# Pacing of the TensorE clock-keeping matmuls in the routing loop and ahead of the expert layers

A Trainium2 kernel in raw Bass, reviewed for correctness before it was run.

## The reference

~~~python
import numpy as np
import jax
import jax.numpy as jnp
def _softmax(x, axis=-1):
    return jax.nn.softmax(x, axis=axis)
def _gelu(x):
    return jax.nn.gelu(x, approximate=True)
def _silu(x):
    return jax.nn.silu(x)
def _sigmoid(x):
    return jax.nn.sigmoid(x)
def _layernorm(x, axis=-1, eps=1e-05):
    m = jnp.mean(x, axis=axis, keepdims=True)
    v = jnp.var(x, axis=axis, keepdims=True)
    return (x - m) / jnp.sqrt(v + eps)
def _scatter_add(tgt, idx, src, axis=0):
    return tgt.at[idx].add(src)
def _segment_sum(src, seg, n):
    return jax.ops.segment_sum(src, seg, n)
kernel_name = 'mk_gps_d1_gnn_r32_007abe'
def setup_inputs(seed: int=0):
    np.random.seed(seed)
    _w = jnp.asarray
    def _rec_inputs():
        import jax
        import jax.numpy as jnp
        _gk = jax.random.key(seed)
        x = -0.0002117 + 1 * jax.random.normal(jax.random.fold_in(_gk, 1), (3125, 256), jnp.float32)
        _s = jax.random.randint(jax.random.fold_in(_gk, 2), (25000,), 0, 3125, jnp.int32)
        _d = jax.random.randint(jax.random.fold_in(_gk, 3), (25000,), 0, 3125, jnp.int32)
        _loop = jnp.arange(3125, dtype=jnp.int32)
        src = jnp.concatenate([_s, _d, _loop])
        dst = jnp.concatenate([_d, _s, _loop])
        _o = jnp.argsort(dst, stable=True)
        src = src[_o]
        dst = dst[_o]
        return (x, src, dst)
    x, src, dst = _rec_inputs()
    def _L0_gnn_setup():
        import jax, jax.numpy as jnp
        import numpy as np
        N_NODES = 3125
        N_EDGES = 100000
        D = 256
        key = jax.random.key(seed)
        ks = jax.random.split(key, 6)
        x = jax.random.normal(ks[0], (N_NODES, D), dtype=jnp.float32)
        edge_src = jax.random.randint(ks[1], (N_EDGES,), 0, N_NODES, dtype=jnp.int32)
        edge_dst = jax.random.randint(ks[2], (N_EDGES,), 0, N_NODES, dtype=jnp.int32)
        w = jnp.ones((1,), dtype=jnp.float32) * 3.0
        W1 = jax.random.normal(ks[3], (64, D), dtype=jnp.float32) * 0.05
        W2 = jax.random.normal(ks[4], (32, 64), dtype=jnp.float32) * 0.1
        W3 = jax.random.normal(ks[5], (D, 32), dtype=jnp.float32) * 0.1
        return {'x': x, 'edge_src': edge_src, 'edge_dst': edge_dst, 'w': w, 'W1': W1, 'W2': W2, 'W3': W3}
    _L0_gnn_all = _L0_gnn_setup()
    _L0_gnn_in = {k: v for k, v in _L0_gnn_all.items() if k in ('w', 'W1', 'W2', 'W3')}
    del _L0_gnn_all
    def _L0_mix_setup():
        import jax, jax.numpy as jnp
        import numpy as np
        NUM_HEADS = 8
        key = jax.random.key(seed)
        ks = jax.random.split(key, 5)
        B, N, C = (8, 512, 256)
        x = jax.random.normal(ks[0], (B, N, C), dtype=jnp.float32)
        Wq = jax.random.normal(ks[1], (C, C), dtype=jnp.float32) * 0.02
        Wkv = jax.random.normal(ks[2], (2 * C, C), dtype=jnp.float32) * 0.02
        Wproj = jax.random.normal(ks[3], (C, C), dtype=jnp.float32) * 0.02
        bproj = jnp.zeros((C,), dtype=jnp.float32)
        return {'x': x, 'Wq': Wq, 'Wkv': Wkv, 'Wproj': Wproj, 'bproj': bproj}
    _L0_mix_all = _L0_mix_setup()
    _L0_mix_in = {k: v for k, v in _L0_mix_all.items() if k in ('Wq', 'Wkv', 'Wproj', 'bproj')}
    del _L0_mix_all
    def _L0_ffn_setup():
        import jax, jax.numpy as jnp
        import numpy as np
        NUM_EXPERTS = 8
        TOP_K = 2
        B, S, D = (8, 256, 256)
        def _moe(tokens, router_w, w1, b1, w2, b2):
            N = tokens.shape[0]
            E = router_w.shape[0]
            logits = tokens.astype(jnp.float32) @ router_w.astype(jnp.float32).T
            probs = jax.nn.softmax(logits, axis=-1)
            rw, re = jax.lax.top_k(probs, TOP_K)
            if TOP_K > 1:
                rw = rw / jnp.maximum(rw.sum(-1, keepdims=True), 1e-12)
            rw = rw.astype(tokens.dtype)
            combine = jnp.zeros((N, E), tokens.dtype).at[jnp.arange(N)[:, None], re].set(rw)
            out = tokens
            for e in range(E):
                h = jax.nn.gelu(tokens @ w1[e] + b1[e], approximate=False)
                y = h @ w2[e] + b2[e]
                out = out + combine[:, e:e + 1] * y
            return out
        key = jax.random.key(seed)
        ks = jax.random.split(key, 4)
        scale = 1.0 / np.sqrt(D).astype(np.float32)
        return {'input_embeddings': jax.random.normal(ks[0], (B, S, D), jnp.float32), 'router_w': jax.random.normal(ks[1], (NUM_EXPERTS, D), jnp.float32) * scale, 'w1': jax.random.normal(ks[2], (NUM_EXPERTS, D, D), jnp.float32) * scale, 'b1': jnp.zeros((NUM_EXPERTS, D), jnp.float32), 'w2': jax.random.normal(ks[3], (NUM_EXPERTS, D, D), jnp.float32) * scale, 'b2': jnp.zeros((NUM_EXPERTS, D), jnp.float32)}
    _L0_ffn_all = _L0_ffn_setup()
    _L0_ffn_in = {k: v for k, v in _L0_ffn_all.items() if k in ('router_w', 'w1', 'b1', 'w2', 'b2')}
    del _L0_ffn_all
    return {'x': x, 'src': src, 'dst': dst, 'L0_gnn_w': _L0_gnn_in['w'], 'L0_gnn_W1': _L0_gnn_in['W1'], 'L0_gnn_W2': _L0_gnn_in['W2'], 'L0_gnn_W3': _L0_gnn_in['W3'], 'L0_mix_Wq': _L0_mix_in['Wq'], 'L0_mix_Wkv': _L0_mix_in['Wkv'], 'L0_mix_Wproj': _L0_mix_in['Wproj'], 'L0_mix_bproj': _L0_mix_in['bproj'], 'L0_ffn_router_w': _L0_ffn_in['router_w'], 'L0_ffn_w1': _L0_ffn_in['w1'], 'L0_ffn_b1': _L0_ffn_in['b1'], 'L0_ffn_w2': _L0_ffn_in['w2'], 'L0_ffn_b2': _L0_ffn_in['b2']}
def reference(x, src, dst, L0_gnn_w, L0_gnn_W1, L0_gnn_W2, L0_gnn_W3, L0_mix_Wq, L0_mix_Wkv, L0_mix_Wproj, L0_mix_bproj, L0_ffn_router_w, L0_ffn_w1, L0_ffn_b1, L0_ffn_w2, L0_ffn_b2):
    import jax
    import jax.numpy as jnp
    def _L0_gnn_ref(x, edge_src, edge_dst, w, W1, W2, W3):
        import jax, jax.numpy as jnp
        import numpy as np
        N_NODES = 3125
        N_EDGES = 100000
        D = 256
        agg = jax.ops.segment_sum(x[edge_dst], edge_src, num_segments=N_NODES)
        y = agg + w * x
        h = jax.nn.relu(jnp.einsum('nd,hd->nh', y, W1))
        h = jax.nn.relu(jnp.einsum('nh,gh->ng', h, W2))
        h = jax.nn.relu(jnp.einsum('ng,og->no', h, W3))
        return h + x
    def _L0_mix_ref(x, Wq, Wkv, Wproj, bproj):
        import jax, jax.numpy as jnp
        import numpy as np
        NUM_HEADS = 8
        B, N, C = x.shape
        h = NUM_HEADS
        d = C // h
        q = jnp.einsum('bnc,oc->bno', x, Wq).reshape(B, N, h, d).transpose(0, 2, 1, 3)
        kv = jnp.einsum('bnc,oc->bno', x, Wkv).reshape(B, N, 2, h, d)
        k = kv[:, :, 0].transpose(0, 2, 1, 3)
        v = kv[:, :, 1].transpose(0, 2, 1, 3)
        q = jax.nn.elu(q) + 1.0
        k = jax.nn.elu(k) + 1.0
        k_sum = k.sum(axis=2)
        D_inv = 1.0 / jnp.maximum(jnp.einsum('bhnd,bhd->bhn', q, k_sum), 1e-06)
        context = jnp.einsum('bhnd,bhne->bhde', k, v)
        attn = jnp.einsum('bhnd,bhde->bhne', q, context) * D_inv[..., None]
        out = attn.transpose(0, 2, 1, 3).reshape(B, N, C)
        out = jnp.einsum('bnc,oc->bno', out, Wproj) + bproj
        return out
    def _L0_ffn_ref(input_embeddings, router_w, w1, b1, w2, b2):
        import jax, jax.numpy as jnp
        import numpy as np
        NUM_EXPERTS = 8
        TOP_K = 2
        B, S, D = (8, 256, 256)
        def _moe(tokens, router_w, w1, b1, w2, b2):
            N = tokens.shape[0]
            E = router_w.shape[0]
            logits = tokens.astype(jnp.float32) @ router_w.astype(jnp.float32).T
            probs = jax.nn.softmax(logits, axis=-1)
            rw, re = jax.lax.top_k(probs, TOP_K)
            if TOP_K > 1:
                rw = rw / jnp.maximum(rw.sum(-1, keepdims=True), 1e-12)
            rw = rw.astype(tokens.dtype)
            combine = jnp.zeros((N, E), tokens.dtype).at[jnp.arange(N)[:, None], re].set(rw)
            out = tokens
            for e in range(E):
                h = jax.nn.gelu(tokens @ w1[e] + b1[e], approximate=False)
                y = h @ w2[e] + b2[e]
                out = out + combine[:, e:e + 1] * y
            return out
        b, s, d = input_embeddings.shape
        tokens = input_embeddings.reshape(b * s, d)
        return _moe(tokens, router_w, w1, b1, w2, b2).reshape(b, s, d)
    xn = _layernorm(x, axis=-1)
    x = x + _L0_gnn_ref(xn, src, dst, L0_gnn_w, L0_gnn_W1, L0_gnn_W2, L0_gnn_W3) + _L0_mix_ref(xn[None], L0_mix_Wq, L0_mix_Wkv, L0_mix_Wproj, L0_mix_bproj)[0]
    x = x + _L0_ffn_ref(_layernorm(x, axis=-1)[None], L0_ffn_router_w, L0_ffn_w1, L0_ffn_b1, L0_ffn_w2, L0_ffn_b2)[0]
    return x
_drawn_inputs = setup_inputs
def setup_inputs(seed=0):
    import zlib
    import numpy as np
    out = dict(_drawn_inputs(seed))
    spreads = {'L0_mix_bproj': (0.0, 0.1), 'L0_ffn_b1': (0.0, 0.497), 'L0_ffn_b2': (0.0, 0.336)}
    factors = {'L0_mix_Wq': 8.0, 'L0_mix_Wkv': 8.0, 'L0_mix_Wproj': 8.0}
    for name, (base, spread) in spreads.items():
        noise = np.random.default_rng([zlib.crc32(name.encode()), seed]).standard_normal(out[name].shape)
        drawn = base * np.exp(spread * noise) if base else spread * noise
        out[name] = jnp.asarray(drawn.astype(out[name].dtype))
    for name, factor in factors.items():
        out[name] = (out[name] * factor).astype(out[name].dtype)
    return out
~~~

## The kernel before

This version passed the check below.

Parts that the change does not touch are left out, as marked.

~~~python
from contextlib import ExitStack
import concourse.bass as bass
import concourse.mybir as mybir
from concourse.alu_op_type import AluOpType as ALU
F32, F16, BF16 = mybir.dt.float32, mybir.dt.float16, mybir.dt.bfloat16
F32R = mybir.dt.float32r
I32, U32 = mybir.dt.int32, mybir.dt.uint32
ACT = mybir.ActivationFunctionType
AX_X = mybir.AxisListType.X
N, D = 3125, 256
NE = 53125
TP = 125
NT = N // TP
J = 5
G = NT // J
EC = NE // TP
P = 128
H1, H2 = 64, 32
NX = 8
HD = 32
NH = D // HD
EPS = 1e-5
MAGIC = 12582912.0
CB = 2 * TP
ROW = D + 6
PART, WIDE = ROW, ROW + D
TOKEN, NEXT, W_LOW, W_HIGH, MEAN, SPAN = range(D, D + 6)
W = 5
NG = N // W
NB = NG // TP
GT = TP // W
CODE = 16384
KW = 126
BLOCKS = [(0, 4), (4, 8), (8, 12), (12, 16), (16, 20), (20, 24), (24, 25)]
NBLK = len(BLOCKS)
MC = 31
ROUT = [(0, 3), (3, 8), (8, 13), (13, 17), (17, 22), (22, 25)]
NR = len(ROUT)
NOW = 17
LATE = NT - NOW
BLOCK = 4
NOW_PAIRS = [((0, 4), (8, 12)), ((4, 8), (12, 16))]
UNITS = 3 * NT
BEHIND = 3
EARLY_COUNTS = {21: (0,), 22: (1, 2), 23: (3, 4), 24: (5, 6)}
XB = 8
NCH = 2 * MC
CAP = 27 * TP
FRONT = 2 * TP
NULLS = MC - -(-N // P)
RR = NX * CAP + NULLS * P
NOWHERE = 65536.0
# ... lines 53 to 56 left out
def build(nc, a, out):
    ztab = nc.dram_tensor("ztab", (N, 3 * H1), BF16, kind="Internal").ap()
    codes = nc.dram_tensor("codes", (NE, 1), F32, kind="Internal").ap()
    xs = nc.dram_tensor("xs", (RR + (P - TP) * NT, ROW), F32, kind="Internal").ap()
    xs_next = nc.dram_tensor("xs_next", (RR, WIDE), F32, kind="Internal").ap()
    with ExitStack() as ctx:
        def sb(name, shape, dt=F32):
            return ctx.enter_context(nc.sbuf_tensor(name, shape, dt))
        def sem(name):
            return ctx.enter_context(nc.semaphore(name))
        bank = [ctx.enter_context(nc.psum_tensor(f"bank{i}", [P, 512], F32)) for i in range(8)]
        agg = bank[0:3]
        lg_ps = bank[3]
        m0, m1, h0, h1 = bank[4:8]
        y0, y1, spare = bank[0:3]
        spread_ps, mix_ps = h0, h1
        ctx_ps = (lg_ps[:, CTX0:CTX0 + D + 1], spare[:, 0:D + 1])
        setup_ps = m1
        den_ps = h0[0:TP, CB:CB + NH]
        xt_ps, hid_ps, y_ps = (y0, y1), (m0, m1), (h0, h1)
        class Region:
            def __init__(self, name, words):
# ... lines 79 to 95 left out
        HOME = LATE * P // 2
# ... lines 97 to 153 left out
        WROW = 4 * D + 2
# ... lines 155 to 298 left out
        span_done, top_done, slot_known = sem("span_done"), sem("top_done"), sem("slot_known")
        sent, landed, spare_rows = sem("sent"), sem("landed"), sem("spare_rows")
        xch_in = [sem(f"xch_in{s}") for s in range(XB)]
        added = [sem(f"added{s}") for s in range(XB)]
# ... lines 303 to 345 left out
        def count_bank(n):
            return m1 if n < NBLK else (m0, m1)[(n - NBLK) % 2]
        block = ctx.enter_context(nc.Block())
        @block.sync
        def _(sp):
# ... lines 351 to 426 left out
            sp.wait_ge(nulls_stored, (2 + 2 * NX) * 16)
            sp.wait_ge(sent, NT * 16)
            for c in range(NCH):
                load_chunk(c)
# ... lines 431 to 433 left out
        def _(pool):
# ... lines 435 to 566 left out
            def send(t):
                nc.gpsimd.indirect_dma_start(xs, bass.IndirectOffsetOnAxis(slot_i[:, t, 0:1], 0),
                                             rows[:, t, :], None).then_inc(sent, 16)
            pool.wait_ge(spare_rows, 16)
            for g, (lo, hi) in enumerate(ROUT):
# ... lines 572 to 598 left out
        def _(act):
# ... lines 600 to 606 left out
            def copy_transposed(t):
                act.wait_ge(t1_ready, t + 1)
                if t >= 2:
                    act.wait_ge(q_ready, t - 1)
                nc.scalar.copy(xnT[:, t % 2, :, :], m0[:, 0:CB].rearrange("p (k n) -> p k n", k=2)
                               ).then_inc(t1_copied, 1)
            def read_projections(t):
# ... lines 614 to 656 left out
            act.wait_ge(g2_ready, 1)
            nc.scalar.activation(h2_at(0, 3)[0:64], ps_at(m0, 0, 3)[0:64], ACT.Relu)
            nc.scalar.activation(h2_at(0, 2)[64:96], ps_at(m0, 0, 2)[64:96], ACT.Relu).then_inc(h2_act, 1)
            def late_first():
                act.wait_ge(agg_ready, 2)
                nc.scalar.activation(h1T[:, 2 * BLOCK * TP:3 * BLOCK * TP], agg[2][:, 0:BLOCK * TP], ACT.Relu
                                     ).then_inc(h1_done, 1)
            def late_second():
                act.wait_ge(g2_ready, 4)
                nc.scalar.activation(h2_at(7, 10)[0:64], ps_at(spare, 0, 3)[0:64], ACT.Relu)
                nc.scalar.activation(h2_at(7, 10, 2)[64:96], ps_at(spare, 0, 3, 2)[64:96], ACT.Relu).then_inc(h2_act, 1)
            def token_scale(g):
                lo, hi = ROUT[g]
# ... lines 670 to 683 left out
            def copy_tokens(g):
# ... lines 685 to 689 left out
                if g == 0:
                    act.wait_ge(late_in[0], (NT + 1) // 2 * 16)
                    act.wait_ge(late_in[1], NT // 2 * 16)
                for k, ps in enumerate((m0, m1)):
                    nc.scalar.copy(tkT[:, g % 2, k, 0:wide], ps[:, 0:wide]).then_inc(tkT_done, 1)
                if n == J:
# ... lines 696 to 1145 left out
        def _(pe):
            def zero(ps, start):
                w = ps.shape[-1]
                return nc.tensor.matmul(ps, zeros[:, 0:ps.shape[0]], zeros[:, 0:w], start=start, stop=not start,
                                        skip_group_check=True)
            def keep_clock(ps, n):
                for _ in range(n):
                    nc.tensor.matmul(ps[:], ones16[:], zeros[:], start=True, stop=True)
            pe.wait_ge(pool_set, 1)
            def transpose(t):
# ... lines 1156 to 1158 left out
                for k in range(2):
                    last = nc.tensor.transpose(m0[:, k * TP:(k + 1) * TP],
                                               xn[:, t % 4, k * P:(k + 1) * P], ident[0:TP, 0:TP])
                last.then_inc(t1_ready, 1)
# ... lines 1163 to 1260 left out
                                         later[t][0:TP, lo:lo + BLOCK, 0:TP], start=False, stop=False,
                                         skip_group_check=True)
            def denominators(t):
                for c in range(2):
                    last = nc.tensor.matmul(den_ps[:, 0:NH], qp_all[:, t, c * TP:(c + 1) * TP], ksum_of[:, c, :],
                                            start=(c == 0), stop=(c == 1))
                return last
            def spread(t):
                pe.wait_ge(widened, t + 1)
                if t >= 1:
                    pe.wait_ge(qn_done, t)
                for c in range(2):
                    last = nc.tensor.transpose(spread_ps[:, c * TP:(c + 1) * TP], wide[:, t % 2, c * P:(c + 1) * P],
                                               ident[0:TP, 0:TP])
                if t + 1 < NT:
                    last = denominators(t + 1)
                last.then_inc(den_spread, 1)
            def attend(t):
                pe.wait_ge(qn_done, t + 1)
                if t >= 1:
                    pe.wait_ge(mix_added, t)
                for c in range(2):
                    last = nc.tensor.matmul(mix_ps[0:TP, 0:D], qn[:, t % 2, c * TP:(c + 1) * TP], mout[:, c, :],
                                            start=(c == 0), stop=(c == 1))
                last.then_inc(mix_ready, 1)
            pe.wait_ge(k_read, NT)
            pe.wait_ge(z_copied, NT)
            for ps in agg[0:2]:
                zero(ps[:], True)
            pe.wait_ge(q_read, NT)
            for i in range(NBLK):
                count_chunks(NBLK + i)
                if i == 2:
                    pe.wait_ge(ctx_copied, 1)
                    for c in range(2):
                        for k in range(2):
                            at = (2 * c + k) * P
                            last = nc.tensor.transpose(mix_ps[:, at:at + P], keyed[:, c, k * P:(k + 1) * P], ident[:])
                    last.then_inc(ctx_turned, 1)
                    zero(agg[2][:], True)
                if i == 4:
                    pe.wait_ge(ksum_done, 1)
                    denominators(0).then_inc(den_ready, 1)
            pe.wait_ge(ctx_back, 1)
            for c in range(2):
                for k in range(2):
                    e = H1 + D + c * P
                    last = nc.tensor.matmul(mix_ps[:, c * P:(c + 1) * P], wzkv[:, k, e:e + P],
                                            mout[:, c, k * P:(k + 1) * P], start=(k == 0), stop=(k == 1))
            last.then_inc(heads_ready, 1)
            spread(0)
            for t in range(1, NT):
                for i in range(NBLK):
                    if t + 1 < NT:
                        count_chunks(NBLK * (t + 1) + i)
                    if t == 1 and i == 2:
                        pe.wait_ge(mix_in, 32)
                        pe.wait_ge(heads_masked, 1)
                        for c in range(2):
                            last = nc.tensor.matmul(mix_ps[:, c * D:(c + 1) * D], mctx[:, c, :], wp[:, c, :],
                                                    start=True, stop=True)
                        last.then_inc(mout_ready, 1)
                    if i == (4 if t == 1 else 0):
                        spread(t)
                    if 2 <= i < 5:
                        add_up(t - 1, i - 2)
                    if t == 1 and i == 6:
                        pe.wait_ge(mout_done, 1)
                    if i == 6:
                        attend(t - 1)
            add_later(0, 12)
            for i in range(3):
                add_up(NT - 1, i)
            with pe.If(pe.value_load(spill[0:1, 0:1], min_val=0, max_val=1) > 0):
                with pe.Fori(0, EC) as c:
                    pe.wait_ge(spill_ready, c + 1)
                    for part in range(3):
                        for lo, hi in (*NOW_PAIRS[0], *NOW_PAIRS[1], (NOW - 1, NOW), (NOW, NOW + BLOCK), (NOW + BLOCK, NT)):
                            last = nc.tensor.matmul(sum_out(lo, hi - lo), spill_rows[:, part, :],
                                                    spill_rhs[:, lo * TP:hi * TP], start=False, stop=False,
                                                    skip_group_check=True)
                    last.then_inc(spill_summed, 1)
            for ps in agg[0:2]:
                zero(ps[:, 0:BLOCK * TP], False)
            zero(lg_ps[:, 0:TP], False).then_inc(agg_ready, 1)
            attend(NT - 1)
            add_later(12, 15)
            pe.wait_ge(adj_done, NBLK * NT)
            def graph2(ps, tiles, first):
                for t in tiles:
                    half, end = rows_of(t)
                    q, at = quad_of(t)
                    last = nc.tensor.matmul(ps[q, (at - first) * TP:(at - first + 1) * TP], w2g[half:end, :],
                                            h1T[half:end, column(t):column(t) + TP], start=True, stop=True)
                return last
            pe.wait_ge(h1_done, 1)
            pe.wait_ge(h1_dve, 1)
            graph2(m0, range(0, 8), 0).then_inc(g2_ready, 1)
            graph2(h0, range(16, 17), 6)
            graph2(m1, range(8, 16), 3).then_inc(g2_ready, 1)
            add_later(15, 18)
            def graph2_late():
                pe.wait_ge(h1_done, 2)
                graph2(spare, range(NOW, NOW + BLOCK), 7).then_inc(g2_ready, 1)
                pe.wait_ge(g2_ready, 3)
                graph2(spare, range(NOW + BLOCK, NT), 7).then_inc(g2_ready, 1)
            def graph3(g):
                lo, hi = ROUT[g]
                if g < 2:
                    pe.wait_ge(h2_act, 1)
                elif g < 4:
                    pe.wait_ge(h2_dve, 1)
                else:
                    pe.wait_ge(h2_act, 2)
                if g >= 1:
                    pe.wait_ge(x2_done, lo)
                for t in range(lo, hi):
                    if t == extra_of(g) and g >= 2:
                        pe.wait_ge(lg_read, g - 1)
                    q, at = quad_of(t)
                    nc.tensor.matmul(by_token(t), h2T[q, at * TP:(at + 1) * TP], w3g[q, :],
                                     start=True, stop=True).then_inc(g3_ready, 1)
            def transpose_tokens(g, units):
                lo, hi = ROUT[g]
                if g == 0:
                    pe.wait_ge(h2_act, 1)
                    pe.wait_ge(h2_dve, 1)
                else:
                    pe.wait_ge(tkT_done, copies_to(g))
                for j in range(hi - lo):
                    pe.wait_ge(tk_done, lo + j + 1)
                    for k in range(2):
                        ps = (m0, m1)[k][:, j * TP:(j + 1) * TP] if j < 4 else h0[:, k * TP:(k + 1) * TP]
                        last = nc.tensor.transpose(ps, xb[:, lo + j, k * P:(k + 1) * P], ident[0:TP, 0:TP])
                    if j in (3, hi - lo - 1):
                        last.then_inc(t3_ready, 1)
                    elif units:
                        add_later(units + j, units + j + 1)
                    else:
                        nc.tensor.matmul(h0[:, P * 2:P * 4], ones16[:], zeros[:, 0:P * 2], start=True, stop=True)
            def logits(g):
                pe.wait_ge(tkT_done, copies_to(g + 1))
                if g == 0:
                    pe.wait_ge(ffn_in, 16)
                else:
                    pe.wait_ge(lg_read, g)
                if g + 1 < NR:
                    pe.wait_ge(x2_done, ROUT[g + 1][1])
                for j in range(ROUT[g][1] - ROUT[g][0]):
                    for k in range(2):
                        last = nc.tensor.matmul(lg_ps[0:TP, j * NX:(j + 1) * NX], tkT[:, g % 2, k, j * TP:(j + 1) * TP],
                                                rw[:, k, :], start=(k == 0), stop=(k == 1))
                last.then_inc(lg_ready, 1)
            def positions(g):
                lo, hi = ROUT[g]
                n = 2 * NX
                pe.wait_ge(oh_done, g + 1)
                if g >= 1:
                    pe.wait_ge(pos_read, g)
                for t in range(lo, hi):
                    later = oh[:, t, :, :].rearrange("p (a r) x -> p a (r x)", a=1).to_broadcast([TP, NT - t, n])
                    nc.tensor.matmul(pos_from(t + 1, NT + 1).rearrange("p (j n) -> p j n", n=n),
                                     ones16[0:TP, 0:TP], later, start=False, stop=(t == NT - 1), skip_group_check=True)
                nc.tensor.matmul(pos_from(lo, hi), before[:], oh[:, lo:hi].rearrange("p j r x -> p (j r x)"),
                                 start=False, stop=True, skip_group_check=True).then_inc(pos_ready, 1)
            graph3(0)
            add_later(18, 24)
            graph3(1)
            add_later(24, 33)
            transpose_tokens(0, 0)
            pe.wait_ge(cum_done, 1)
            pe.wait_ge(mix_added, NT)
            nc.tensor.matmul(pos_from(0, NT + 1).rearrange("p (j n) -> p j n", n=2 * NX), ones16[0:TP, 0:TP],
                             cum[:].rearrange("p (a n) -> p a n", a=1).to_broadcast([TP, NT + 1, 2 * NX]),
                             start=True, stop=False, skip_group_check=True)
            add_later(33, 39)
            logits(0)
            graph3(2)
            add_later(39, 45)
            transpose_tokens(1, 45)
            positions(0)
            add_later(48, 57)
            logits(1)
            graph3(3)
            add_later(57, 63)
            transpose_tokens(2, 63)
            positions(1)
            add_later(66, UNITS)
            zero(spare[:, 0:BLOCK * TP], False).then_inc(agg_ready, 1)
            logits(2)
            graph2_late()
            for g in range(2, NR):
                if g + 1 < NR:
                    transpose_tokens(g + 1, 0)
                if g + 2 < NR:
                    graph3(g + 2)
                positions(g)
                if g + 1 < NR:
                    keep_clock(spare, 3)
                    logits(g + 1)
            def turn_rows(c):
                pe.wait_ge(xch_in[c % XB], (c // XB + 1) * 16)
                if c >= 2:
                    pe.wait_ge(xT_done, c - 1)
                for k in range(2):
                    last = nc.tensor.transpose(xt_ps[c % 2][:, k * P:(k + 1) * P], xch[:, c % XB, k * P:(k + 1) * P],
                                               ident[:])
                last.then_inc(xt_ready, 1)
            def first_layer(c):
                pe.wait_ge(xT_done, c + 1)
                pe.wait_ge(w_copied, c + 1)
                if c >= 2:
                    pe.wait_ge(gelu_done, c - 1)
                for f in range(2):
                    for k in range(2):
                        last = nc.tensor.matmul(hid_ps[c % 2][:, f * P:(f + 1) * P],
                                                wc[:, c % 3, k * D + f * P:k * D + (f + 1) * P],
                                                xT[:, c % 2, k * P:(k + 1) * P], start=(k == 0), stop=(k == 1))
                last.then_inc(hid_ready, 1)
            def second_layer(c):
                pe.wait_ge(gelu_done, c + 1)
                if c >= 2:
                    pe.wait_ge(ys_done, c - 1)
                nc.tensor.matmul(y_ps[c % 2][:, 0:D], ones16[:], b2c[:, c % 3, :], start=True, stop=False)
                for f in range(2):
                    last = nc.tensor.matmul(y_ps[c % 2][:, 0:D], hT[:, c % 2, f * P:(f + 1) * P],
                                            wc[:, c % 3, (2 + f) * D:(3 + f) * D], start=False, stop=(f == 1))
                last.then_inc(y_ready, 1)
            pe.wait_ge(tkT_done, copies_to(NR))
            keep_clock(m0, 22)
            pe.wait_ge(pos_read, NR)
            pe.wait_ge(x2_done, NT)
            pe.wait_ge(table_done, 1)
            keep_clock(m0, 8)
            turn_rows(0)
            turn_rows(1)
            first_layer(0)
            for c in range(NCH):
                if c + 2 < NCH:
                    turn_rows(c + 2)
                if c + 1 < NCH:
                    first_layer(c + 1)
                second_layer(c)
def kernel(**inputs):
    import numpy as np
    import concourse.bacc as bacc
    from concourse.bass_utils import run_bass_kernel_spmd
    g = {k: np.asarray(v) for k, v in inputs.items()}
    arrays = {
        "x": g["x"], "src": g["src"], "dst": g["dst"], "w": g["L0_gnn_w"],
        "W1T": g["L0_gnn_W1"].T, "W2T": g["L0_gnn_W2"].T, "W3T": g["L0_gnn_W3"].T,
        "WqT": g["L0_mix_Wq"].T, "WkvT": g["L0_mix_Wkv"].T, "WpT": g["L0_mix_Wproj"].T,
        "bp": g["L0_mix_bproj"], "rT": g["L0_ffn_router_w"].T,
        "w1": g["L0_ffn_w1"], "w2": g["L0_ffn_w2"], "b2": g["L0_ffn_b2"],
        "b1T": g["L0_ffn_b1"].reshape(NX * 2, P).T,
    }
    arrays = {k: np.ascontiguousarray(v) for k, v in arrays.items()}
    nc = bacc.Bacc("TRN2", target_bir_lowering=False, num_devices=1)
    a = {k: nc.dram_tensor(f"in_{k}", v.shape, mybir.dt.from_np(v.dtype), kind="ExternalInput").ap()
         for k, v in arrays.items()}
    out = nc.dram_tensor("out", (N, D), F32, kind="ExternalOutput").ap()
    build(nc, a, out)
    r = run_bass_kernel_spmd(nc, [{f"in_{k}": v for k, v in arrays.items()}], core_ids=[0])
    return r.results[0]["out"]
~~~

## The change

The change keeps the PE array busy in two stretches where it would otherwise idle and drop to half clock. In the routing loop, eight more dummy matmuls into `spare` follow each `logits(g + 1)`. Before the expert phase, one burst of 22 dummy matmuls is replaced by 12, then seven bursts of 5 released as the last row scatters finish on `sent`, and the burst of 8 before `turn_rows(0)` is replaced by 14. No computed value is meant to change.

~~~diff
--- before.py
+++ after.py
@@ -1457,8 +1457,9 @@
                 positions(g)
                 if g + 1 < NR:
                     keep_clock(spare, 3)
                     logits(g + 1)
+                    keep_clock(spare, 8)
             def turn_rows(c):
                 pe.wait_ge(xch_in[c % XB], (c // XB + 1) * 16)
                 if c >= 2:
                     pe.wait_ge(xT_done, c - 1)
@@ -1486,13 +1487,16 @@
                     last = nc.tensor.matmul(y_ps[c % 2][:, 0:D], hT[:, c % 2, f * P:(f + 1) * P],
                                             wc[:, c % 3, (2 + f) * D:(3 + f) * D], start=False, stop=(f == 1))
                 last.then_inc(y_ready, 1)
             pe.wait_ge(tkT_done, copies_to(NR))
-            keep_clock(m0, 22)
+            keep_clock(m0, 12)
+            for left in range(6, -1, -1):
+                pe.wait_ge(sent, (NT - left) * 16)
+                keep_clock(m0, 5)
             pe.wait_ge(pos_read, NR)
             pe.wait_ge(x2_done, NT)
             pe.wait_ge(table_done, 1)
-            keep_clock(m0, 8)
+            keep_clock(m0, 14)
             turn_rows(0)
             turn_rows(1)
             first_layer(0)
             for c in range(NCH):
~~~

## The check

The check is the build for the chip, then a run in the instruction-level simulator with its race detector on. The run must end, and the outputs must be finite and agree with the reference within bounds. The ways it can end:

A. it passes
B. a data race: two accesses to the same memory (SBUF, PSUM or DRAM) that nothing orders, a PSUM bank conflict among them
C. a semaphore race: a wait that different increments can meet, or an increment or clear that is not ordered with a wait and can change what the wait sees
D. deadlock or hang: instructions wait on each other for ever, whether the build finds the cycle, the simulator stops, or the run times out
E. NaN or inf turns up in an output or on the way
F. wrong values: finite, but they differ from the reference by more than the check allows
G. a read of memory that was never written or still holds another tile's data, or an access out of bounds
H. the build refuses the kernel: no space, an operand or instruction that the hardware rules do not allow, or a check of the builder such as low-precision accumulation
I. the chip stops the program with an error

## The review, before the run

The change adds only dummy matmuls and seven waits on PE. The risks are a dummy write landing on live PSUM, a wait that never ends, and a wait whose meaning is not fixed.

**`spare` (bank 2).** `keep_clock` overwrites all 512 columns with `start=True`.
- The live data there are the late sums and then the `graph2_late` output, which ACT reads in `late_second`.
- At g=2, `graph3(4)` waits `h2_act` 2. That wait precedes the existing `keep_clock(spare, 3)`, so the bank is already dead at that point.
- Between those 3 matmuls and the new 8, PE runs only `logits(g + 1)`, which writes `lg_ps`. No new live data can appear in `spare`.
- The last new burst comes at g=4. The expert phase then uses `y0`, `y1`, `m0`, `m1`, `h0`, `h1`, but not `spare`. Safe.

**`m0` (bank 4).** Its last outside reader is ACT's token copy.
- `pe.wait_ge(tkT_done, copies_to(NR))` stands before the first burst, as it did before the change.
- The next writer is `first_layer(0)` on PE itself, in program order.
- The old code already filled `m0` both before and after the `pos_read`, `x2_done` and `table_done` waits. Going from 30 to 12 + 35 + 14 = 61 matmuls opens no new overlap. Safe.

**Operands.** `ones16` and `zeros` are constants that earlier `keep_clock` calls already read. Shapes and dtypes are unchanged, and no result depends on the dummy output.

**Deadlock.** The loop waits for 19·16=304, then 320, 336, 352, 368, 384 and 400.
- `sp.wait_ge(sent, NT * 16)` already requires 25·16=400, so the total is reachable.
- The sends need slots and finished rows. PE has already issued `positions(5)` and all of `graph3` by then.
- `turn_rows(0)` needs chunks that sync loads only after `sent` reaches 400. Making PE wait for 400 therefore adds no cycle.

**What `sent` means at 304 to 384.** This is the least trustworthy place. Every `send(t)` is an `indirect_dma_start(...)` ending in `.then_inc(sent, 16)`, and all 25 share the one semaphore.
- The only earlier visible wait is for the full total, which only one set of increments can meet: all of them.
- The new `pe.wait_ge(sent, (NT - left) * 16)` stops at partial totals.
- `ROUT` ends with groups (17, 22) and (22, 25). Tiles 17 to 21 and 22 to 24 belong to the same routing group, and nothing in `send` waits on `sent`.
- With several of these in flight, 304 need not mean that sends 0 to 18 have landed. Increments from sends 19, 20 or 21 can fill the count.
- The Trainium skill's DMA page says this directly: completion is not FIFO per issuing engine, and two DMAs in flight on one semaphore make an intermediate count ambiguous.
- Only dummy matmuls follow these waits, so the numbers cannot go wrong. A race detector that checks semaphores judges the wait itself, though, not what it protects.
- The rest of the kernel avoids this form. `xch_in` and `added` hold one semaphore per slot, and the visible waits on `late_in` are for what look like full totals.
- A pool-side wait between sends in the omitted lines would close this doubt. Nothing shown supplies one.

**Numerics.** Unchanged. The gating affects timing only.

Chances: A 0.31, B 0.02, C 0.62, D 0.02, E 0.00, F 0.01, G 0.01, H 0.01, I 0.00.

Forecast: C

## The result

The version failed with a semaphore race.

~~~text
SemaphoreRace: PE (I-9087) waits for semaphore $225 sent >= 304, which can be met by Pool (I-1827) (incremented it to 16), Pool (I-1830) (incremented it to 32), Pool (I-1833) (incremented it to 48), Pool (I-1839) (incremented it to 64), Pool (I-1842) (incremented it to 80), Pool (I-1845) (incremented it to 96), Pool (I-1848) (incremented it to 112), Pool (I-1851) (incremented it to 128), Pool (I-1857) (incremented it to 144), Pool (I-1860) (incremented it to 160), Pool (I-1863) (incremented it to 176), Pool (I-1866) (incremented it to 192), Pool (I-1869) (incremented it to 208), Pool (I-1875) (incremented it to 224), Pool (I-1878) (incremented it to 240), Pool (I-1881) (incremented it to 256), Pool (I-1884) (incremented it to 272), Pool (I-1890) (incremented it to 288), Pool (I-1893) (incremented it to 304) and also by Pool (I-1839) (incremented it to 64), Pool (I-1842) (incremented it to 80), Pool (I-1845) (incremented it to 96), Pool (I-1848) (incremented it to 112), Pool (I-1851) (incremented it to 128), Pool (I-1857) (incremented it to 144), Pool (I-1860) (incremented it to 160), Pool (I-1863) (incremented it to 176), Pool (I-1866) (incremented it to 192), Pool (I-1869) (incremented it to 208), Pool (I-1875) (incremented it to 224), Pool (I-1878) (incremented it to 240), Pool [cut]
~~~

## The repair

A later version passed the same check. Against the failing version:

~~~diff
--- before.py
+++ after.py
@@ -1482,25 +1482,24 @@
                 pe.wait_ge(gelu_done, c + 1)
                 if c >= 2:
                     pe.wait_ge(ys_done, c - 1)
                 nc.tensor.matmul(y_ps[c % 2][:, 0:D], ones16[:], b2c[:, c % 3, :], start=True, stop=False)
                 for f in range(2):
                     last = nc.tensor.matmul(y_ps[c % 2][:, 0:D], hT[:, c % 2, f * P:(f + 1) * P],
                                             wc[:, c % 3, (2 + f) * D:(3 + f) * D], start=False, stop=(f == 1))
                 last.then_inc(y_ready, 1)
             pe.wait_ge(tkT_done, copies_to(NR))
-            keep_clock(m0, 12)
-            for left in range(6, -1, -1):
-                pe.wait_ge(sent, (NT - left) * 16)
-                keep_clock(m0, 5)
+            keep_clock(m0, 30)
             pe.wait_ge(pos_read, NR)
             pe.wait_ge(x2_done, NT)
             pe.wait_ge(table_done, 1)
+            keep_clock(m0, 12)
+            pe.wait_ge(sent, NT * 16)
             keep_clock(m0, 14)
             turn_rows(0)
             turn_rows(1)
             first_layer(0)
             for c in range(NCH):
                 if c + 2 < NCH:
                     turn_rows(c + 2)
                 if c + 1 < NCH:
                     first_layer(c + 1)
~~~

## Which parts matter

Each of these was run through the same check:

- only the part of the repair at lines 1491 to 1494 (from `keep_clock(m0, 12)`) of the failing version: passed the check
- only the part of the repair at lines 1498 to 1498 (from `keep_clock(m0, 14)`) of the failing version: failed with a semaphore race, as before

## Why

The fault is the new loop on PE:

`for left in range(6, -1, -1):`
`pe.wait_ge(sent, (NT - left) * 16)`

With `NT` = 25 it waits for 304, 320, 336, 352, 368, 384 and 400. Every `send(t)` is an indirect DMA on the Pool queue that ends in `.then_inc(sent, 16)`. All 25 therefore share one semaphore, and the full total is 400. The first six thresholds fall short of that total.

The message is about the first of them, `sent >= 304`. That needs 304 / 16 = 19 increments. The first set listed has 19 Pool instructions, I-1827 to I-1893. The gaps in their numbers cut them into 3, 5, 5, 4 and 2. That matches `ROUT`: groups of 3, 5, 5 and 4, then the first two tiles of (17, 22). In code order these are sends 0 to 18, the set a reader of the loop would expect.

The second set starts at I-1839, the fourth send. The first three sends, I-1827, I-1830 and I-1833, are missing from its start. Group (17, 22) ends after 22 sends, and 22 − 3 = 19. So sends 3 to 21 would also give exactly 304. The message is cut before it names the end of that set, so this ending is inferred.

The tool thus holds that later sends may complete while the three sends of the first group have not. The wait can be met by different sets of DMAs, and it says nothing definite about which rows have landed. The figures in brackets, such as "incremented it to 64", do not stop the tool from counting a set without the first three.

A wait for 400 differs. With 25 increments of 16 in all, only the whole set reaches it. The sync engine's `sp.wait_ge(sent, NT * 16)` has that form and passed before the change.

The runs of parts decide which lines of the repair matter. The part from `keep_clock(m0, 12)`, which replaces the burst of 12 and the loop by `keep_clock(m0, 30)`, passed alone. Removing the partial waits is therefore the whole cure, and it is a real one: no wait on an ambiguous count remains in that stretch.

The other part adds `keep_clock(m0, 12)` and `pe.wait_ge(sent, NT * 16)` before `keep_clock(m0, 14)`. Alone it failed as before, because the loop was still there. It restores some of the pacing with a threshold that is safe, and is not needed to pass. The counts 12, 14 and 30, and the `keep_clock(spare, 8)` that the repair keeps, have nothing to do with the fault.

Not settled: whether the tool would also have objected to 320 through 384, since only the wait for 304 is reported. Some lines of the Pool program are left out above, so what they wait for between sends is known only through the tool's verdict that later sends may complete before those of the first group. A loop keeping only its last trip (`left` = 0) was not run by itself.

## On a chip

Going by the code, wrong values are not to be expected: each partial wait guards only dummy matmuls into `m0`, and the real reads in `turn_rows` wait on `xch_in`. By the Trainium skill's page "DMA: Bandwidth & Descriptors", when in-flight DMAs share a semaphore, a later DMA's increments can fill the count before an earlier one has landed, so a burst could start earlier than meant and the pacing could drift. No run on a chip is shown.

## The review in hindsight

The review was right. The deciding step was to ask what `sent` means at 304 to 384 rather than whether it gets there: "With several of these in flight, 304 need not mean that sends 0 to 18 have landed. Increments from sends 19, 20 or 21 can fill the count." That is the tool's objection, and three later sends standing in for three missing ones fits the second set in the message. It also kept two questions apart. The dummy matmuls make the values safe, but the checker judges the wait itself.

One flaw is small. The overlap was argued from routing groups, with the sentence "Tiles 17 to 21 and 22 to 24 belong to the same routing group", which reads as one group although `ROUT` makes them two. The message shows a wider reach: the sends left out of the second set are the three of the first group, four groups before the threshold. No shared group is needed. It is enough that sends past the threshold may complete before some of the first 19.

## What to carry to other kernels

When a change adds a wait on a semaphore that several DMAs increment, compare the threshold with the total of all increments that can have reached it by then. Where nothing orders those transfers, a count short of that total names no definite set: it can be met by later transfers while earlier ones are outstanding. This holds even when the wait merely paces dummy work, because the checker judges the wait and not what it protects. If partial progress is needed, the Trainium skill's DMA page advises one semaphore per in-flight slot.
